# A change to a kernel

A Trainium2 kernel in Tile. Each change is traced through the code before it is run; then its result is given, and at the end why.

## The inputs

From the reference program:

~~~python
kernel_name = 'mk_xattn_ffn_d1_seqx_r2_36c7b2'
~~~

The reference program's inputs, by name, type and shape:

~~~text
x: float32 [32, 100, 512]
ctx_1024: float32 [32, 722, 512]
L0_xattn_WQ: float32 [512, 512]
L0_xattn_WK: float32 [512, 512]
L0_xattn_WV: float32 [512, 512]
L0_xattn_Wfc: float32 [512, 512]
L0_xattn_bfc: float32 [512]
L0_ffn_gate_w: float32 [16, 512]
L0_ffn_Wg: float32 [16, 1024, 512]
L0_ffn_Wu: float32 [16, 1024, 512]
L0_ffn_Wd: float32 [16, 512, 1024]
L0_ffn_Ws_g: float32 [1024, 512]
L0_ffn_Ws_u: float32 [1024, 512]
L0_ffn_Ws_d: float32 [512, 1024]
~~~

## The kernel

This version passes the check below.

~~~python
from contextlib import ExitStack, nullcontext
import concourse.bass as bass
import concourse.tile as tile
from concourse import mybir
from concourse._compat import with_exitstack
F32 = mybir.dt.float32
FR = mybir.dt.float32r
U32 = mybir.dt.uint32
AF = mybir.ActivationFunctionType
ALU = mybir.AluOpType
AX = mybir.AxisListType
PSUM = bass.MemoryType.PSUM
B, S, D, H, DK = 32, 100, 512, 16, 32
T = B * S
NE, CAP, FF = 16, 12, 1024
NC4 = D // 128
NFC = FF // 128
NSB = 8
SB = T // NSB
TCKW = dict(schedule_with_timeline_sim=True)
FB = dict(x1=6, xn=2, g=2, h=2)
KVB = [2, 2, 3, 3, 3, 3, 3, 3, 3]
KSTART = [sum(KVB[:j]) for j in range(len(KVB))]
KMAX = 384
KS = 1
FC_AT = 9
BUF = dict(cr=4, raw=6, cx=8, x=5, v=2, kk=2, kt=3, vt=2, q=3, p=5, pt=5, y=2, pj=2, sc=1, tr=2)
GROUPS = [3, 2, 3, 3, 3, 3, 3, 3, 2]
GMAX = 384
NSLOT = B * CAP
NST = NSLOT // 128
EPS = 1e-5
NEG = -3.0e38
ISCALE = 1.0 / (DK ** 0.5)
def f32(ap):
    return ap.bitcast(F32)
class Env:
    pass
def mm3(nc, out, terms, first=True, last=True, by_term=False):
    seq = [(t, p) for p in ((0, 0), (0, 1), (1, 0)) for t in terms]
    if by_term:
        seq = [(t, p) for t in terms for p in ((0, 0), (0, 1), (1, 0))]
    n = len(seq)
    for i, (t, (a, b)) in enumerate(seq):
        r = nc.tensor.matmul(out, t[0][a], t[1][b],
                             start=(first and i == 0), stop=(last and i == n - 1))
    return r.ins
def attention(tc, K, F):
    nc = tc.nc
    with ExitStack() as ctx, ExitStack() as kvctx:
        def pool(name, bufs, stack=ctx, **kw):
            return stack.enter_context(tc.tile_pool(name=name, bufs=bufs, **kw))
        wqp = pool("a_wq", 1)
        xn1 = pool("a_xn1", 1)
        ktp = pool("a_kt", BUF["kt"])
        qp = pool("a_q", BUF["q"])
        cst = pool("a_c", 1)
        stp = pool("a_st", 3)
        vp = pool("a_v", BUF["v"])
        pp = pool("a_p", BUF["p"])
        ptp = pool("a_pt", BUF["pt"])
        yp = pool("a_y", BUF["y"])
        wvp = pool("a_wv", 1, kvctx, side="right")
        vtp = pool("a_vt", BUF["vt"], kvctx, side="right")
        raw = pool("a_raw", BUF["raw"], kvctx, side="right")
        wkp = pool("a_wk", 1, kvctx, side="right")
        kkp = pool("a_kk", BUF["kk"], kvctx, side="right")
        crp = pool("a_cr", BUF["cr"], kvctx, side="right")
        cxp = pool("a_cx", BUF["cx"], kvctx, side="right")
        xp = pool("a_x", BUF["x"], kvctx, side="right")
        xnp = [pool("a_xn0", 1, kvctx, side="right"), xn1]
        scctx = ctx.enter_context(ExitStack())
        ps_kv = pool("a_kv", BUF["pj"], space=PSUM)
        ps_sc = pool("a_sc", BUF["sc"], scctx, space=PSUM, side="right")
        ps_ms = pool("a_ms", BUF["tr"], space=PSUM)
        mask = cst.tile([S, S], F32, name="mask")
        WH, WL = [], []
        for w, wpool in enumerate((wkp, wvp, wqp)):
            WH.append(wpool.tile([128, NC4, D], FR, name=f"wh{w}"))
            WL.append(wpool.tile([128, NC4, D], FR, name=f"wl{w}"))
        nsb = K.nsb
        def split(hi, lo, src, eng=None):
            nc.scalar.copy(hi, src)
            (eng or nc.vector).tensor_tensor(lo, src, f32(hi), ALU.subtract)
        def load_w(w, dk):
            r = raw.tile([128, D], F32, name="raw")
            nc.sync.dma_start(r, K.wA[w, :, dk, :])
            return r
        def split_w(w, dk, r):
            split(WH[w][:, dk, :], WL[w][:, dk, :], r)
        def load_wc(w, c):
            r = raw.tile([128, D], F32, name="raw")
            nc.sync.dma_start(r.rearrange("p (d n) -> p d n", d=NC4),
                              K.wA[w, :, :, c * 128:(c + 1) * 128])
            return r
        def split_wc(w, c, r, eng=None):
            cs = slice(c * 128, (c + 1) * 128)
            split(WH[w][:, :, cs], WL[w][:, :, cs], r.rearrange("p (d n) -> p d n", d=NC4), eng)
        cur = {}
        def ctx_load(j, d):
            t0, n = KSTART[j] * 128, KVB[j] * 128
            cr = crp.tile([128, KMAX], F32, name="cr")
            nc.sync.dma_start(cr[:, 0:n], K.ctxT[d, :, t0:t0 + n])
            cur["cr", j, d] = cr
        def ctx_split(j, d, eng=nc.gpsimd):
            n = KVB[j] * 128
            cr = cur.pop(("cr", j, d))
            h = cxp.tile([128, KMAX], FR, name="cxh")
            l = cxp.tile([128, KMAX], FR, name="cxl")
            nc.scalar.copy(h[:, 0:n], cr[:, 0:n])
            eng.tensor_tensor(l[:, 0:n], cr[:, 0:n], f32(h[:, 0:n]), ALU.subtract)
            cur.setdefault(("ch", j), []).append(h)
            cur.setdefault(("cl", j), []).append(l)
        def x_load(sb, b):
            if b == 0:
                cur["xh", sb] = xnp[sb % 2].tile([128, NC4, SB], FR, name="xnh")
                cur["xl", sb] = xnp[sb % 2].tile([128, NC4, SB], FR, name="xnl")
            xt = xp.tile([S, D], F32, name="xt")
            r0 = (sb * 4 + b) * S
            nc.sync.dma_start(xt, K.x[r0:r0 + S, :])
            cur["x", sb, b] = xt
        def x_stats(sb, b):
            st = stp.tile([S, 6], F32, name="bst")
            mv = stp.tile([S, 2], F32, name="mv")
            rs = stp.tile([S, 1], F32, name="rs")
            nc.vector.bn_stats(st, cur["x", sb, b])
            nc.vector.bn_aggr(mv, st)
            nc.gpsimd.tensor_scalar(rs, mv[:, 1:2], EPS, None, ALU.add)
            nc.gpsimd.tensor_tensor(rs, rs, K.nhalf[0:S, 0:1], ALU.pow)
            cur["mv", sb, b] = mv, rs
        def x_norm(sb, b):
            xt = cur["x", sb, b]
            mv, rs = cur["mv", sb, b]
            nc.vector.tensor_scalar(xt, xt, mv[:, 0:1], rs, ALU.subtract, ALU.mult)
        def x_turn(sb, b):
            xt = cur["x", sb, b]
            tp = ps_ms.tile([128, NC4, 128], F32, name="ms")
            for dk in range(NC4):
                nc.tensor.transpose(tp[:, dk, 0:S], xt[:, dk * 128:(dk + 1) * 128],
                                    K.ident[0:S, 0:S])
            cs = slice(b * S, (b + 1) * S)
            split(cur["xh", sb][:, :, cs], cur["xl", sb][:, :, cs], tp[:, :, 0:S])
        def vproj(j, i):
            ps = ps_kv.tile([128, D], F32, name="kv")
            cs = slice(i * 128, (i + 1) * 128)
            ch, cl = cur["ch", j], cur["cl", j]
            mm3(nc, ps, [((ch[d][:, cs], cl[d][:, cs]),
                          (WH[1][:, d, :], WL[1][:, d, :])) for d in range(NC4)],
                by_term=(j == 0))
            return ps
        def vkeep(j, i, ps):
            v = vtp.tile([128, D], F32, name="vt")
            nc.scalar.copy(v, ps)
            t0 = (KSTART[j] + i) * 128
            nc.sync.dma_start(K.vD[t0:t0 + 128, :], v)
        def kproj(j, c):
            n = KVB[j] * 128
            cs = slice(c * 128, (c + 1) * 128)
            ch, cl = cur["ch", j], cur["cl", j]
            pk = ps_kv.tile([128, D], F32, name="kv")
            mm3(nc, pk[:, 0:n], [((WH[0][:, d, cs], WL[0][:, d, cs]),
                                  (ch[d][:, 0:n], cl[d][:, 0:n])) for d in range(NC4)],
                by_term=(j == 0))
            return pk
        def kkeep(j, c, pk):
            t0, n = KSTART[j] * 128, KVB[j] * 128
            kk = kkp.tile([128, KMAX], F32, name="kk")
            nc.scalar.copy(kk[:, 0:n], pk[:, 0:n])
            nc.sync.dma_start(K.kD[:, c, t0:t0 + n], kk[:, 0:n])
        def kload(u):
            sb, c = divmod(u, NC4)
            kt = ktp.tile([128, SB], F32, name="kt")
            nc.sync.dma_start(kt, K.kD[:, c, sb * SB:(sb + 1) * SB])
            cur["k", u] = kt
        def vload(sb):
            v = vp.tile([S, 4, D], F32, name="v")
            nc.sync.dma_start(v, K.vD[sb * SB:(sb + 1) * SB, :].rearrange("(b s) d -> s b d", b=4))
            for b in range(4):
                cur["v", sb, b] = v[:, b, :]
        def qproj(u):
            sb, c = divmod(u, NC4)
            cs = slice(c * 128, (c + 1) * 128)
            nh, nl = cur["xh", sb], cur["xl", sb]
            pq = ps_kv.tile([128, D], F32, name="kv")
            mm3(nc, pq[:, 0:SB], [((WH[2][:, d, cs], WL[2][:, d, cs]),
                                   (nh[:, d, :], nl[:, d, :])) for d in range(NC4)])
            return pq
        def qkeep(u, pq):
            q = qp.tile([128, SB], F32, name="q")
            nc.scalar.copy(q, pq[:, 0:SB])
            cur["q", u] = q
        def scores(u):
            q, kt = cur["q", u], cur["k", u]
            sc = ps_sc.tile([S, 4, D], F32, name="sc")
            for b in range(4):
                cs = slice(b * S, (b + 1) * S)
                for h in range(4):
                    rows = slice(32 * h, 32 * h + 32)
                    nc.tensor.matmul(sc[:, h, cs], q[rows, cs], kt[rows, cs], start=True, stop=True)
            cur["sc", u] = sc
        def sm_max(u, hb):
            sc = cur["sc", u]
            p = pp.tile([S, 2, 4, S], F32, name="p")
            mx = stp.tile([S, 8], F32, name="mx")
            for bb in range(2):
                b = hb * 2 + bb
                cs = slice(b * S, (b + 1) * S)
                for h in range(4):
                    nc.vector.tensor_tensor_reduce(
                        out=p[:, bb, h, :], in0=sc[:, h, cs], in1=mask, scale=ISCALE,
                        scalar=NEG, op0=ALU.add, op1=ALU.max,
                        accum_out=mx[:, bb * 4 + h:bb * 4 + h + 1])
            pv = p.rearrange("p b h k -> p (b h) k")
            cur["p", u, hb] = p, pv, mx
        def sm_sub(u, hb):
            p, pv, mx = cur["p", u, hb]
            nc.gpsimd.tensor_tensor(pv, pv, mx[:, :, None].to_broadcast([S, 8, S]), ALU.subtract)
        def sm_exp(u, hb):
            pv = cur["p", u, hb][1]
            nc.scalar.activation(pv, pv, AF.Exp)
        def sm_sum(u, hb):
            p, pv, mx = cur["p", u, hb]
            sm = stp.tile([S, 8], F32, name="sm")
            nc.vector.tensor_reduce(sm, pv, AX.X, ALU.add)
            nc.vector.reciprocal(sm, sm)
            cur["sm", u, hb] = sm
        def sm_mul(u, hb):
            pv, sm = cur["p", u, hb][1], cur["sm", u, hb]
            nc.gpsimd.tensor_tensor(pv, pv, sm[:, :, None].to_broadcast([S, 8, S]), ALU.mult)
        def p_turn(u, b):
            p = cur["p", u, b // 2][0]
            tp = ps_ms.tile([128, NC4, 128], F32, name="ms")
            for h in range(4):
                nc.tensor.transpose(tp[0:S, h, 0:S], p[:, b % 2, h, :], K.ident[0:S, 0:S])
            cur["tp", u, b] = tp
        def p_keep(u, b):
            pt = ptp.tile([S, 4, S], F32, name="pt")
            nc.scalar.copy(pt, cur["tp", u, b][0:S, :, 0:S])
            cur["pt", u, b] = pt
        def values(u):
            sb, c = divmod(u, NC4)
            ys = ps_ms.tile([128, NC4, 128], F32, name="ms")
            for b in range(4):
                pt, v = cur["pt", u, b], cur["v", sb, b]
                for h in range(4):
                    d0 = c * 128 + 32 * h
                    nc.tensor.matmul(ys[32 * h:32 * h + 32, b, 0:S], v[:, d0:d0 + 32],
                                     pt[:, h, :], start=True, stop=True)
            cur["y", u] = ys
        def y_keep(u):
            sb, c = divmod(u, NC4)
            y = yp.tile([128, SB], F32, name="y")
            nc.scalar.copy(y.rearrange("p (b s) -> p b s", b=4), cur["y", u][:, :, 0:S])
            q = nc.scalar if u == nsb * NC4 - 1 else nc.sync
            q.dma_start(K.yD[c, :, sb * SB:(sb + 1) * SB], y)
        NU = nsb * NC4
        blocks = range(2, len(KVB))
        def prologue():
            nc.gpsimd.dma_start(mask, K.mask)
            wk = [load_wc(0, 0)]
            for d in range(NC4):
                ctx_load(0, d)
            wk += [load_wc(0, c) for c in range(1, NC4)]
            wv = [load_w(1, 0), load_w(1, 1)]
            split_wc(0, 0, wk[0])
            for d in range(NC4):
                ctx_split(0, d, nc.vector)
            wv.append(load_w(1, 2))
            for b in range(2):
                x_load(0, b)
            p0 = kproj(0, 0)
            split_wc(0, 1, wk[1])
            wv.append(load_w(1, 3))
            kkeep(0, 0, p0)
            p0 = kproj(0, 1)
            split_wc(0, 2, wk[2])
            split_wc(0, 3, wk[3])
            for b in range(2, 4):
                x_load(0, b)
            for d in range(NC4):
                ctx_load(1, d)
            wq = [load_wc(2, 0), load_wc(2, 1)]
            kkeep(0, 1, p0)
            p0 = kproj(0, 2)
            split_w(1, 0, wv[0])
            split_w(1, 1, wv[1])
            kkeep(0, 2, p0)
            p0 = kproj(0, 3)
            split_w(1, 2, wv[2])
            x_stats(0, 0)
            split_w(1, 3, wv[3])
            wq += [load_wc(2, 2), load_wc(2, 3)]
            kkeep(0, 3, p0)
            p0 = vproj(0, 0)
            x_norm(0, 0)
            x_stats(0, 1)
            x_stats(0, 2)
            x_norm(0, 1)
            x_stats(0, 3)
            for d in range(NC4):
                ctx_split(1, d, nc.vector)
            x_norm(0, 2)
            x_norm(0, 3)
            vkeep(0, 0, p0)
            p0 = vproj(0, 1)
            split_wc(2, 0, wq[0])
            for d in range(NC4):
                ctx_load(2, d)
            x_load(1, 0)
            vkeep(0, 1, p0)
            for c in range(NC4):
                kkeep(1, c, kproj(1, c))
                if c == 0:
                    for b in range(4):
                        x_turn(0, b)
                if c:
                    split_wc(2, c, wq[c], nc.gpsimd)
                    ctx_split(2, c - 1)
                else:
                    kload(0)
            ctx_load(3, 0)
            vkeep(1, 0, vproj(1, 0))
        with tc.manual_schedule():
            prologue()
            for u in range(NU):
                sb, c = divmod(u, NC4)
                mine, a, back = u < NU, u - 1, u - 2
                a = a if a >= 0 else None
                back = back if back >= 0 else None
                j, ck = divmod(u - KS, NC4)
                j += 2
                kv = mine and j in blocks
                vv = kv and ck < KVB[j]
                jn, d = divmod(u + NC4 - KS, NC4)
                jn += 2
                jl, dl = divmod(u + NC4 + 2 - KS, NC4)
                jl += 2
                xs = mine and sb + 1 < nsb
                end = u - (NU - 3)
                if mine:
                    if u > 0:
                        kload(u)
                    if jl in blocks and (jl, dl) != (3, 0):
                        ctx_load(jl, dl)
                    sn, bn = divmod(u + 5, NC4)
                    if sn < nsb:
                        x_load(sn, bn)
                if FC_AT <= u < FC_AT + NC4:
                    fr = load_w(3, u - FC_AT)
                if u == FC_AT + NC4:
                    F.load_consts()
                if end == 0:
                    F.chunk_load()
                    F.chunk_load()
                if end == 1:
                    pr.add(0)
                    pr.stats(0)
                    pr.rsqrt(0)
                if end == 2:
                    pr.add(2)
                    pr.stats(2)
                    pr.rsqrt(1)
                    pr.store(0)
                if a is not None:
                    scores(a)
                if u - 3 >= 0:
                    y_keep(u - 3)
                if a is not None:
                    sm_max(a, 0)
                    sm_sub(a, 0)
                    sm_max(a, 1)
                    sm_sub(a, 1)
                if end == 0:
                    pr.bias(0)
                if end == 1:
                    pr.bias(1)
                if end == 2:
                    pr.rsqrt(2)
                if mine:
                    qkeep(u, qproj(u))
                if a is not None:
                    sm_exp(a, 0)
                if end == 0:
                    pr.split_y(0)
                if back is not None:
                    p_turn(back, 0)
                    p_turn(back, 1)
                    p_keep(back, 0)
                    p_keep(back, 1)
                if xs:
                    x_stats(sb + 1, c)
                if end == 0:
                    pr.split_y(1)
                if end == 2:
                    pr.norm(1)
                if a is not None:
                    sm_exp(a, 1)
                    sm_sum(a, 0)
                    sm_mul(a, 0)
                if kv:
                    kkeep(j, ck, kproj(j, ck))
                if end == 1:
                    pr.fc(1)
                    pr.norm(0)
                    F.chunk_split(0, 0)
                if end == 2:
                    pr.turn(0)
                    pr.norm(2)
                if mine and c == 1:
                    vload(sb)
                if back is not None:
                    p_turn(back, 2)
                    p_turn(back, 3)
                    p_keep(back, 2)
                    p_keep(back, 3)
                if xs:
                    x_norm(sb + 1, c)
                if a is not None:
                    sm_sum(a, 1)
                    sm_mul(a, 1)
                if end == 0:
                    pr.split_y(2)
                if end == 1:
                    pr.bias(2, nc.vector)
                    pr.add(1)
                    pr.stats(1)
                if mine and jn in blocks:
                    ctx_split(jn, d)
                if FC_AT <= u < FC_AT + NC4:
                    F.fc_split(u - FC_AT, fr)
                if u == 0:
                    vkeep(1, 1, vproj(1, 1))
                if vv:
                    vkeep(j, ck, vproj(j, ck))
                if xs:
                    x_turn(sb + 1, c)
                if end == 0:
                    pr.fc(0)
                if end == 1:
                    pr.fc(2)
                if end == 2:
                    F.chunk_split(0, 1)
                    pr.turn(1)
                if back is not None:
                    values(back)
                if end == -1:
                    kvctx.close()
                    F.open_first()
                    pr = F.prep(0, lambda: ps_kv.tile([128, D], F32, name="kv"),
                                lambda: ps_ms.tile([128, NC4, 128], F32, name="ms"))
                    pr.load_y()
                    for i in range(pr.nt):
                        pr.load_x(i)
            last = NU - 1
            pr.store(1)
            scores(last)
            y_keep(last - 2)
            for hb in range(2):
                sm_max(last, hb)
                sm_sub(last, hb)
            for b in range(4):
                p_turn(last - 1, b)
                p_keep(last - 1, b)
            pr.turn(2)
            values(last - 1)
            for hb in range(2):
                sm_exp(last, hb)
                sm_sum(last, hb)
                sm_mul(last, hb)
                if hb == 0:
                    y_keep(last - 1)
                    pr.logits()
                    F.chunk_split(0, 2)
            pr.store(2)
            F.chunk_split(1)
            scctx.close()
            F.open_gu()
            F.begin(pr.done())
            pr.tokens()
            for b in range(4):
                p_turn(last, b)
                p_keep(last, b)
            F.begun()
            values(last)
            y_keep(last)
class FeedForward:
    def __init__(self, tc, K, top):
        self.tc, self.K, self.nc = tc, K, tc.nc
        self.starts = [sum(GROUPS[:g]) for g in range(len(GROUPS))]
        self.sw, self.raws, self.asked, self.nxt = {}, {}, 0, 0
        self.pend = self.late = None
        self.scat = {}
        def pool(name, bufs):
            return top.enter_context(tc.tile_pool(name=name, bufs=bufs, side="right"))
        wfp = pool("f_wf", 1)
        self.wfh = wfp.tile([128, NC4, D], FR, name="wfh")
        self.wfl = wfp.tile([128, NC4, D], FR, name="wfl")
        self.bfc = wfp.tile([128, D], F32, name="bfc")
        self.base = wfp.tile([128, 4], F32, name="base")
        self.gr = wfp.tile([128, NC4, NE], F32, name="gr")
        self.gw = wfp.tile([128, NC4, 64], FR, name="gw")
        self.LG = wfp.tile([128, T // 128, NE], F32, name="LG")
        self.stacks = [top.enter_context(ExitStack()) for _ in range(3)]
    def load_consts(self):
        nc, K, gw, gr = self.nc, self.K, self.gw, self.gr
        nc.sync.dma_start(self.bfc, K.bfc)
        nc.sync.dma_start(self.base, K.base)
        nc.sync.dma_start(gr, K.gwT)
        nc.gpsimd.memset(f32(gw), 0.0)
        nc.scalar.copy(gw[:, :, 0:NE], gr)
        nc.vector.tensor_tensor(gw[:, :, 32:32 + NE], gr, f32(gw[:, :, 0:NE]), ALU.subtract)
    def fc_split(self, d, r):
        nc = self.nc
        nc.scalar.copy(self.wfh[:, d, :], r)
        nc.vector.tensor_tensor(self.wfl[:, d, :], r, f32(self.wfh[:, d, :]), ALU.subtract)
    def pool(self, k, name, bufs, **kw):
        return self.stacks[k].enter_context(
            self.tc.tile_pool(name=name, bufs=bufs, reuse_waits="tile", **kw))
    def open_first(self):
        def pool(name, bufs):
            return self.pool(0, name, bufs, side="right")
        self.stp = pool("f_st", 4)
        self.bigp = pool("f_big", 2)
        self.yp = pool("f_y", 1)
        self.rawp = pool("f_raw", 2)
        self.x1p = pool("f_x1", FB["x1"])
        self.xnp = pool("f_xn", FB["xn"])
        self.wp = [pool("f_w0", 1), pool("f_w1", 1)]
        self.xtp = [pool("f_xt0", 1)]
        self.gp = pool("f_g", FB["g"])
        self.hp = pool("f_h", FB["h"])
    def open_gu(self):
        self.ps_gu = self.pool(1, "f_gu", 3, space=PSUM, side="right")
    def open_rest(self):
        def pool(name, bufs, **kw):
            return self.pool(2, name, bufs, **kw)
        self.wp += [pool(f"f_w{f}", 1) for f in range(2, NFC)]
        self.xtp.append(pool("f_xt1", 1))
        self.cst = pool("f_c", 1)
        self.ps_m = pool("f_m", 2, space=PSUM)
        self.ps_dn = pool("f_dn", 3, space=PSUM)
    def xt_tiles(self):
        p = self.xtp[self.nxt % 2]
        self.nxt += 1
        return (p.tile([128, NC4, GMAX], FR, name="xh"), p.tile([128, NC4, GMAX], FR, name="xl"))
    def chunk_load(self):
        n = self.asked
        if n < NFC * (self.K.ne + 2):
            self.raws[n] = self.rawp.tile([128, 3 * D], F32, name="wraw")
            e = n // NFC % (self.K.ne + 1)
            self.nc.sync.dma_start(self.raws[n], self.K.wE[e, n % NFC])
            self.asked += 1
    def chunk_split(self, n, part=None):
        nc, f = self.nc, n % NFC
        if n not in self.sw:
            hl = self.wp[f].tile([128, 2, 3 * D], FR, name=f"whl{f}")
            self.sw[n] = hl[:, 0, :], hl[:, 1, :]
        h, l = self.sw[n]
        r = self.raws[n]
        cs = slice(0, 3 * D) if part is None else slice(part * D, (part + 1) * D)
        nc.scalar.copy(h[:, cs], r[:, cs])
        nc.vector.tensor_tensor(l[:, cs], r[:, cs], f32(h[:, cs]), ALU.subtract)
        if part in (None, 2):
            self.chunk_load()
    def prep(self, g, pm=None, pt=None):
        if pm is None:
            pm = lambda: self.ps_m.tile([128, D], F32, name="m")
            pt = lambda: pm().rearrange("p (c t) -> p c t", c=NC4)
        return Prep(self, g, pm, pt)
    def gate_up(self, n, xh, xl, nt):
        return self.hidden(nt, *self.gate_up_mm(n, xh, xl, nt))
    def gate_up_mm(self, n, xh, xl, nt):
        nc, t = self.nc, nt * 128
        wh, wl = self.sw[n]
        pg = self.ps_gu.tile([128, D], F32, name="gu")
        pu = self.ps_gu.tile([128, D], F32, name="gu")
        for o, p in ((0, pg), (D, pu)):
            mm3(nc, p[:, 0:t], [((wh[:, o + d * 128:o + d * 128 + 128],
                                  wl[:, o + d * 128:o + d * 128 + 128]),
                                 (xh[:, d, 0:t], xl[:, d, 0:t])) for d in range(NC4)])
        return pg, pu, wh, wl
    def hidden(self, nt, pg, pu, wh, wl):
        nc, t = self.nc, nt * 128
        g = self.gp.tile([128, GMAX], F32, name="g")
        nc.scalar.activation(g[:, 0:t], pg[:, 0:t], AF.Gelu)
        nc.vector.tensor_tensor(g[:, 0:t], g[:, 0:t], pu[:, 0:t], ALU.mult)
        hh = self.hp.tile([128, GMAX], FR, name="hh")
        hl = self.hp.tile([128, GMAX], FR, name="hl")
        nc.scalar.copy(hh[:, 0:t], g[:, 0:t])
        nc.vector.tensor_tensor(hl[:, 0:t], g[:, 0:t], f32(hh[:, 0:t]), ALU.subtract)
        return hh, hl, wh, wl
    def down(self):
        if not self.pend:
            return
        acc, f, nt, sink, (hh, hl, wh, wl) = self.pend
        self.pend = None
        for i in range(nt):
            cs = slice(i * 128, (i + 1) * 128)
            if f == 0:
                acc.append(self.ps_dn.tile([128, D], F32, name="dn"))
            mm3(self.nc, acc[i], [((hh[:, cs], hl[:, cs]), (wh[:, 2 * D:], wl[:, 2 * D:]))],
                first=(f == 0), last=(f == NFC - 1))
            if f == NFC - 1:
                sink(i, acc[i])
    def begin(self, ready):
        self.ready = {0: ready}
        xh, xl, x1s = ready
        self.started = self.gate_up_mm(0, xh, xl, GROUPS[0])
    def begun(self):
        self.started = self.hidden(GROUPS[0], *self.started)
    def job(self, e, xh, xl, nt, sink, mid, post):
        acc = []
        for f in range(NFC):
            if self.started:
                parts, self.started = self.started, None
            else:
                parts = self.gate_up(e * NFC + f, xh, xl, nt)
            for p in mid.get(f, []):
                p()
            self.down()
            self.pend = acc, f, nt, sink, parts
            for p in post.get(f, []):
                p()
    def run(self):
        self.open_rest()
        ng = len(GROUPS) - 1
        def at(d, f, *calls):
            d.setdefault(f, []).extend(calls)
        for g in range(ng):
            mid, post = {}, {}
            if g == 0:
                for f in range(NFC - 2):
                    at(post, f, lambda f=f: self.chunk_split(f + 2))
            if g + 1 < ng:
                p = self.prep(g + 1)
                z = 0
                if g + 2 == ng:
                    z = 2
                    q = Late(self, ng)
                    at(post, 0, q.split_y)
                    at(mid, 1, lambda: q.fc(0))
                    at(mid, 2, lambda: q.fc(1))
                    for i in range(q.nt):
                        at(post, 1 + i, lambda q=q, i=i: q.ln(i))
                        at(post, 2 + i, lambda q=q, i=i: q.store(i))
                        at(mid, 3 + i, lambda q=q, i=i: q.turn(i))
                    at(mid, 5, q.logits)
                    at(post, 5, q.tokens)
                at(post, z, p.load_y, *[lambda i=i: p.load_x(i) for i in range(p.nt)])
                at(post, z + 1, *[lambda i=i: p.bias(i) for i in range(p.nt)])
                at(post, z + 1, p.split_y)
                for i in range(p.nt):
                    f = z + 2 + i
                    at(mid, f, lambda p=p, i=i: p.fc(i))
                    at(post, f, lambda p=p, i=i: p.ln(i))
                    at(post, min(f + 1, 7), lambda p=p, i=i: p.store(i))
                    at(mid, min(f + 2, 7), lambda p=p, i=i: p.turn(i))
                if z == 0:
                    at(mid, 7, p.logits)
                    at(post, 7, p.tokens)
            if g + 3 == ng:
                q = Late(self, ng)
                at(post, 6, q.load_y)
                at(post, 7, q.bias)
            if g == ng - 1:
                r = self.route = Route(self)
                at(mid, 0, p.logits)
                at(post, 0, p.tokens, lambda: Route.softmax(self))
                at(mid, 1, lambda: r.turn(0, 12))
                at(mid, 2, lambda: r.turn(12, 12), lambda: r.turn(24, 1))
                at(post, 2, r.load)
                at(post, 3, *[lambda j=j: r.top(j) for j in range(4)], r.exchange)
                at(mid, 5, r.slots)
                at(post, 5, lambda: self.gather(0, r))
                for i in range(NST):
                    at(mid, 7, lambda i=i: self.gturn(0, i))
                for f in range(1, NFC):
                    at(post, f, lambda f=f: self.chunk_split(NFC + f - 1))
            xh, xl, x1s = self.ready.pop(g)
            self.job(0, xh, xl, GROUPS[g], self.shared_sink(self.starts[g], x1s), mid, post)
            if g + 1 < ng:
                self.ready[g + 1] = p.done()
        for e in range(self.K.ne):
            mid, post = {}, {}
            if e + 1 < self.K.ne:
                at(post, 0, lambda: self.gather(e + 1, r))
                for i in range(NST):
                    at(mid, 3 + i, lambda i=i: self.gturn(e + 1, i))
            else:
                at(post, 0, self.late.load)
            at(post, 0, lambda: self.chunk_split(NFC * (e + 2) - 1))
            for f in range(1, NFC):
                at(post, f, lambda f=f: self.chunk_split(NFC * (e + 2) + f - 1))
            xh, xl = self.xg
            self.job(e + 1, xh, xl, NST, self.expert_sink(e), mid, post)
        q, ne = self.late, self.K.ne
        xh, xl = self.xg
        self.job(ne + 1, xh, xl, q.nt, q.sink, {},
                 {0: [lambda: self.chunk_split(NFC * (ne + 2) - 1)], 5: [q.load_out]})
        self.down()
    def shared_sink(self, t0, x1s):
        def sink(i, ps):
            self.nc.vector.tensor_tensor(x1s[i], ps, x1s[i], ALU.add)
            self.nc.sync.dma_start(self.K.out[(t0 + i) * 128:(t0 + i + 1) * 128, :], x1s[i])
        return sink
    def gather(self, e, r):
        nc = self.nc
        self.gx = self.bigp.tile([128, NST, D], F32, name="big")
        for j in range(NST):
            i = e * NST + j
            nc.gpsimd.indirect_dma_start(
                out=self.gx[:, j, :], out_offset=None, in_=self.K.xn,
                in_offset=bass.IndirectOffsetOnAxis(ap=r.isl[:, i:i + 1], axis=0))
    def gturn(self, e, j):
        nc = self.nc
        if j == 0:
            self.xg = self.xt_tiles()
        xh, xl = self.xg
        tp = self.ps_m.tile([128, D], F32, name="m")
        for d in range(NC4):
            nc.tensor.transpose(tp[:, d * 128:(d + 1) * 128],
                                self.gx[:, j, d * 128:(d + 1) * 128], self.K.ident)
        tv = tp.rearrange("p (c t) -> p c t", c=NC4)
        cs = slice(j * 128, (j + 1) * 128)
        nc.scalar.copy(xh[:, :, cs], tv)
        nc.vector.tensor_tensor(xl[:, :, cs], tv, f32(xh[:, :, cs]), ALU.subtract)
    def expert_sink(self, e):
        nc, tc, scat, r = self.nc, self.tc, self.scat, self.route
        def sink(j, ps):
            i = e * NST + j
            o = self.x1p.tile([128, D], F32, name="x1")
            nc.scalar.activation(o, ps, AF.Copy, scale=r.wsl[:, i:i + 1])
            ins = nc.gpsimd.indirect_dma_start(
                out=self.K.out, out_offset=bass.IndirectOffsetOnAxis(ap=r.isl[:, i:i + 1], axis=0),
                in_=o, in_offset=None, compute_op=ALU.add).ins
            for x in scat.get(e, []):
                tc.declare_no_dep(ins, x, reason="one expert's slots are different tokens")
            for x in scat.get(e - 1, []):
                tc.add_manual_dep(ins, x.name, mybir.DependencyInfo(
                    mybir.DependencyClass.Sync, mybir.DependencyReason.DATA))
            scat.setdefault(e, []).append(ins)
        return sink
class Prep:
    def __init__(self, F, g, pm, pt):
        self.F, self.pm, self.pt = F, pm, pt
        self.t0, self.nt = F.starts[g], GROUPS[g]
        self.xb, self.ps, self.mv, self.xn = {}, {}, {}, {}
        self.xh = None
    def load_y(self):
        F, n, t0 = self.F, self.nt * 128, self.t0
        self.yr = F.bigp.tile([128, NC4, GMAX], F32, name="big")
        F.nc.sync.dma_start(self.yr[:, :, 0:n],
                            F.K.yD[:, :, t0 * 128:t0 * 128 + n].rearrange("c p t -> p c t"))
    def split_y(self, i=None):
        nc, yr, n = self.F.nc, self.yr, self.nt * 128
        if not i:
            self.yh = self.F.yp.tile([128, NC4, GMAX], FR, name="yh")
            self.yl = self.F.yp.tile([128, NC4, GMAX], FR, name="yl")
        cs = slice(0, n) if i is None else slice(i * 128, (i + 1) * 128)
        nc.scalar.copy(self.yh[:, :, cs], yr[:, :, cs])
        nc.vector.tensor_tensor(self.yl[:, :, cs], yr[:, :, cs], f32(self.yh[:, :, cs]), ALU.subtract)
    def rows(self, i):
        return slice((self.t0 + i) * 128, (self.t0 + i + 1) * 128)
    def load_x(self, i):
        self.xb[i] = self.F.x1p.tile([128, D], F32, name="x1")
        self.F.nc.sync.dma_start(self.xb[i], self.F.K.x[self.rows(i), :])
    def bias(self, i, eng=None):
        (eng or self.F.nc.gpsimd).tensor_tensor(self.xb[i], self.xb[i], self.F.bfc, ALU.add)
    def fc(self, i):
        F, cs = self.F, slice(i * 128, (i + 1) * 128)
        self.ps[i] = self.pm()
        mm3(F.nc, self.ps[i], [((self.yh[:, d, cs], self.yl[:, d, cs]),
                                (F.wfh[:, d, :], F.wfl[:, d, :])) for d in range(NC4)])
    def add(self, i):
        self.F.nc.vector.tensor_tensor(self.xb[i], self.ps.pop(i), self.xb[i], ALU.add)
    def stats(self, i):
        F, nc = self.F, self.F.nc
        st = F.stp.tile([128, 6], F32, name="bst")
        mv = F.stp.tile([128, 2], F32, name="mv")
        nc.vector.bn_stats(st, self.xb[i])
        nc.vector.bn_aggr(mv, st)
        self.mv[i] = mv
    def rsqrt(self, i):
        F, nc = self.F, self.F.nc
        rs = F.stp.tile([128, 1], F32, name="rs")
        nc.gpsimd.tensor_scalar(rs, self.mv[i][:, 1:2], EPS, None, ALU.add)
        nc.gpsimd.tensor_tensor(rs, rs, F.K.nhalf[:, 0:1], ALU.pow)
        self.mv[i] = self.mv[i], rs
    def norm(self, i):
        F, nc = self.F, self.F.nc
        mv, rs = self.mv[i]
        xn = F.xnp.tile([128, D], F32, name="xn")
        nc.vector.tensor_scalar(xn, self.xb[i], mv[:, 0:1], rs, ALU.subtract, ALU.mult)
        self.xn[i] = xn
    def ln(self, i):
        self.add(i)
        self.stats(i)
        self.rsqrt(i)
        self.norm(i)
    def store(self, i):
        self.F.nc.sync.dma_start(self.F.K.xn[self.rows(i), :], self.xn[i])
    def turn(self, i):
        F, nc, cs = self.F, self.F.nc, slice(i * 128, (i + 1) * 128)
        if self.xh is None:
            self.xh, self.xl = F.xt_tiles()
        tv = self.pt()
        for d in range(NC4):
            nc.tensor.transpose(tv[:, d, :], self.xn[i][:, d * 128:(d + 1) * 128], F.K.ident)
        nc.scalar.copy(self.xh[:, :, cs], tv)
        nc.vector.tensor_tensor(self.xl[:, :, cs], tv, f32(self.xh[:, :, cs]), ALU.subtract)
    def logits(self):
        F, nc, n = self.F, self.F.nc, self.nt * 128
        lg = self.pm()
        for t, xx in enumerate((self.xh, self.xl)):
            for d in range(NC4):
                nc.tensor.matmul(lg[0:64, 0:n], F.gw[:, d, :], xx[:, d, 0:n],
                                 start=(t == 0 and d == 0), stop=(t == 1 and d == NC4 - 1))
        lt = F.yp.tile([NE, D], F32, name="so")
        nc.scalar.copy(lt[:, 0:n], lg[32:32 + NE, 0:n])
        nc.vector.tensor_tensor(lt[:, 0:n], lt[:, 0:n], lg[0:NE, 0:n], ALU.add)
        self.lt = lt
    def tokens(self):
        F, nc, nt, t0 = self.F, self.F.nc, self.nt, self.t0
        tk = self.pm()
        for i in range(nt):
            nc.tensor.transpose(tk[:, i * NE:(i + 1) * NE], self.lt[:, i * 128:(i + 1) * 128],
                                F.K.ident[0:NE, 0:NE])
        nc.vector.tensor_copy(F.LG[:, t0:t0 + nt, :],
                              tk[:, 0:nt * NE].rearrange("p (i e) -> p i e", e=NE))
    def done(self):
        return self.xh, self.xl, [self.xb[i] for i in range(self.nt)]
class Late(Prep):
    def __init__(self, F, g):
        if F.late is None:
            F.late = self
            m = lambda: F.ps_m.tile([128, D], F32, name="m")
            super().__init__(F, g, m, lambda: m().rearrange("p (c t) -> p c t", c=NC4))
        else:
            self.__dict__ = F.late.__dict__
    def load_y(self):
        F = self.F
        super().load_y()
        x = F.bigp.tile([128, NC4, GMAX], F32, name="big").rearrange("p c t -> p (c t)")
        for i in range(self.nt):
            self.xb[i] = x[:, i * D:(i + 1) * D]
            F.nc.sync.dma_start(self.xb[i], F.K.x[self.rows(i), :])
    def bias(self):
        for i in range(self.nt):
            super().bias(i)
    def store(self, i):
        super().store(i)
        self.F.nc.sync.dma_start(self.F.K.out[self.rows(i), :], self.xb[i])
    def tokens(self):
        super().tokens()
        n = self.nt * 128
        for k, t in enumerate((self.xh, self.xl)):
            self.F.nc.sync.dma_start(self.F.K.xT[k], f32(t[:, :, 0:n]))
    def load(self):
        F, n = self.F, self.nt * 128
        F.xg = F.xt_tiles()
        for k, t in enumerate(F.xg):
            F.nc.sync.dma_start(f32(t[:, :, 0:n]), F.K.xT[k])
    def load_out(self):
        F = self.F
        self.o = []
        for i in range(self.nt):
            o = F.x1p.tile([128, D], F32, name="x1")
            F.nc.sync.dma_start(o, F.K.out[self.rows(i), :])
            self.o.append(o)
    def sink(self, i, ps):
        F = self.F
        F.nc.vector.tensor_tensor(self.o[i], ps, self.o[i], ALU.add)
        F.nc.sync.dma_start(F.K.out[self.rows(i), :], self.o[i])
class Route:
    def __init__(self, F):
        self.F, self.nc = F, F.nc
    @staticmethod
    def softmax(F):
        nc, LG, NT = F.nc, F.LG, T // 128
        sm = F.cst.tile([128, 2, NT], F32, name="rsm")
        nc.vector.tensor_reduce(sm[:, 0], LG, AX.X, ALU.max)
        nc.vector.tensor_tensor(LG, LG, sm[:, 0, :, None].to_broadcast([128, NT, NE]), ALU.subtract)
        nc.scalar.activation(LG, LG, AF.Exp)
        nc.vector.tensor_reduce(sm[:, 1], LG, AX.X, ALU.add)
        nc.vector.reciprocal(sm[:, 1], sm[:, 1])
        nc.vector.tensor_tensor(LG, LG, sm[:, 1, :, None].to_broadcast([128, NT, NE]), ALU.mult)
    def turn(self, b0, nb):
        F, nc = self.F, self.nc
        so = F.bigp.tile([128, NC4, GMAX], F32, name="big").rearrange("p c t -> p (c t)")
        for t0 in range(0, nb, 4):
            nt = min(4, nb - t0)
            tb = F.ps_m.tile([128, D], F32, name="m")
            for i in range(nt):
                nc.tensor.transpose(tb[0:NE, i * 128:(i + 1) * 128], F.LG[:, b0 + t0 + i, :],
                                    F.K.ident)
            nc.vector.tensor_copy(so[0:NE, t0 * 128:(t0 + nt) * 128], tb[0:NE, 0:nt * 128])
        nc.sync.dma_start(F.K.sD[:, b0 * 128:(b0 + nb) * 128], so[0:NE, 0:nb * 128])
    def load(self):
        F, nc = self.F, self.nc
        sc = F.bigp.tile([128, NC4, GMAX], F32, name="big")
        self.sv, self.s2 = sc[:, :, 0:S], sc[:, :, S:2 * S]
        nc.sync.dma_start(self.sv, F.K.sD.rearrange("e (b t) -> (e b) t", t=S)
                          .rearrange("(p j) t -> p j t", j=4))
        self.v8 = F.cst.tile([128, 4, 16], F32, name="v8")
        self.i8 = F.cst.tile([128, 4, 16], U32, name="i8")
    def top(self, j):
        nc, v8, i8, sv, s2 = self.nc, self.v8, self.i8, self.sv, self.s2
        nc.vector.max(v8[:, j, 0:8], sv[:, j, :])
        nc.vector.max_index(i8[:, j, 0:8], v8[:, j, 0:8], sv[:, j, :])
        nc.vector.match_replace(s2[:, j, :], v8[:, j, 0:8], sv[:, j, :], -1.0)
        nc.vector.max(v8[:, j, 8:16], s2[:, j, :])
        nc.vector.max_index(i8[:, j, 8:16], v8[:, j, 8:16], s2[:, j, :])
    def exchange(self):
        F, nc = self.F, self.nc
        pk = F.cst.tile([128, 2, 4, CAP], F32, name="pk")
        nc.vector.tensor_copy(pk[:, 0], self.v8[:, :, 0:CAP])
        nc.vector.tensor_copy(pk[:, 1], self.i8[:, :, 0:CAP])
        nc.vector.tensor_tensor(pk[:, 1], pk[:, 1],
                                F.base[:, :, None].to_broadcast([128, 4, CAP]), ALU.add)
        nc.sync.dma_start(F.K.rD.rearrange("t (p s) -> p t s", p=128),
                          pk.rearrange("p t j c -> p t (j c)"))
        self.rr = F.cst.tile([NE * NST, 2, 128], F32, name="rr")
        nc.sync.dma_start(self.rr, F.K.rD.rearrange("t (i l) -> i t l", l=128))
    def slots(self):
        F, nc, n = self.F, self.nc, NE * NST
        ps = F.ps_m.tile([128, D], F32, name="m")
        for t in range(2):
            nc.tensor.transpose(ps[:, t * n:(t + 1) * n], self.rr[:, t, :], F.K.ident[0:n, 0:n])
        self.wsl = F.cst.tile([128, n], F32, name="wsl")
        self.isl = F.cst.tile([128, n], U32, name="isl")
        nc.vector.tensor_copy(self.wsl, ps[:, 0:n])
        nc.vector.tensor_copy(self.isl, ps[:, n:2 * n])
@with_exitstack
def tile_kernel(ctx, tc, x, ctxT, wA, wE, bfc, gwT, ident, mask, base, out):
    nc = tc.nc
    K = Env()
    K.nsb, K.ne = NSB, NE
    K.x, K.ctxT, K.wA, K.wE, K.bfc, K.gwT, K.mask, K.base, K.out = \
        x, ctxT, wA, wE, bfc, gwT, mask, base, out
    dram = ctx.enter_context(tc.tile_pool(name="dram", bufs=1, space=bass.MemoryType.DRAM))
    K.kD = dram.tile([128, NC4, T], F32, name="kD")
    K.vD = dram.tile([T, D], F32, name="vD")
    K.yD = dram.tile([NC4, 128, T], F32, name="yD")
    K.xn = dram.tile([T, D], F32, name="xnD")
    K.xT = dram.tile([2, 128, NC4, GROUPS[-1] * 128], F32, name="xTD")
    K.sD = dram.tile([NE, T], F32, name="sD")
    K.rD = dram.tile([2, NE * NSLOT], F32, name="rD")
    top = ctx.enter_context(tc.tile_pool(name="top", bufs=1))
    K.ident = top.tile([128, 128], F32, name="ident")
    K.nhalf = top.tile([128, 4], F32, name="nhalf")
    nc.scalar.dma_start(K.ident, ident)
    nc.vector.memset(K.nhalf, -0.5)
    F = FeedForward(tc, K, ctx)
    attention(tc, K, F)
    E = mybir.EngineType
    with tc.manual_schedule(engines={E.PE, E.Activation, E.DVE, E.SP}):
        F.run()
def kernel(**inputs):
    import numpy as np
    import concourse.bacc as bacc
    from concourse.bass_utils import run_bass_kernel_spmd
    g = {k: np.asarray(v) for k, v in inputs.items()}
    a, m = "L0_xattn_", "L0_ffn_"
    def kxm(w):
        return w.T.reshape(NC4, 128, -1).transpose(1, 0, 2)
    def chunks(wg, wu, wd):
        parts = []
        for w in (wg, wu):
            t = w.reshape(NFC, 128, NC4, 128).transpose(0, 3, 2, 1)
            parts.append(t.reshape(NFC, 128, D))
        parts.append(wd.T.reshape(NFC, 128, D))
        return np.concatenate(parts, axis=2)
    wE = [chunks(g[m + "Ws_g"], g[m + "Ws_u"], g[m + "Ws_d"])]
    for e in range(NE):
        wE.append(chunks(g[m + "Wg"][e], g[m + "Wu"][e], g[m + "Wd"][e]))
    ctx = g["ctx_1024"][:, :S]
    rows = np.arange(128)[:, None] * 4 + np.arange(4)[None, :]
    arrays = {
        "x": g["x"].reshape(T, D),
        "ctxT": ctx.reshape(T, NC4, 128).transpose(1, 2, 0),
        "wA": np.stack([kxm(g[a + n]) for n in ("WK", "WV", "WQ", "Wfc")]),
        "wE": np.stack(wE),
        "bfc": np.broadcast_to(g[a + "bfc"], (128, D)),
        "gwT": kxm(g[m + "gate_w"]),
        "ident": np.eye(128, dtype=np.float32),
        "mask": np.where(np.tril(np.ones((S, S), bool)), 0.0, -1e30).astype(np.float32),
        "base": ((rows % B) * S).astype(np.float32),
    }
    arrays = {k: np.ascontiguousarray(v) for k, v in arrays.items()}
    nc = bacc.Bacc("TRN2", target_bir_lowering=False, num_devices=1)
    args = [nc.dram_tensor(k, list(v.shape), F32, kind="ExternalInput").ap() for k, v in arrays.items()]
    args.append(nc.dram_tensor("out_0_dram", [T, D], F32, kind="ExternalOutput").ap())
    with tile.TileContext(nc, **TCKW) as tc:
        tile_kernel(tc, *args)
    r = run_bass_kernel_spmd(nc, [arrays], core_ids=[0])
    return r.results[0]["out_0_dram"].reshape(B, S, D)
~~~

## The check

Each version is built for the chip and then run in the instruction-level simulator with its race detector on. The run must end, and the outputs must be finite and agree with the reference within bounds. A version can fail by a data race, a semaphore race, a deadlock, NaN or inf, wrong values, a read of memory that it has not written, or a refusal by the build. The simulator fills memory that was never written with NaN and refuses most reads of bytes that still belong to an earlier tile. Tile gives a tile its slot at its first write; tiles of one tag take their slots in the order in which the code first writes them, while other ready work may be reordered; a deadlock over slots is found when the kernel is built. The race detector takes semaphore waits and drains, with what follows from them, as order. Queue order serves between TensorE's matmuls and transposes, except in the row-tile case below; on another engine it does not order a compute instruction's write after an earlier compute instruction's read, whatever the distance. It also counts as data races, when nothing orders them, two engines on one PSUM bank and 32-partition quadrant, reads included; two matmuls from different row tiles of one tiling mode into one bank and quadrant; and two Pool instructions in which different Q7 cores both read or both write the same 16 partitions, the cores being counted from each operand's start partition. A wait on an engine's compute instruction covers its earlier compute instructions. Most reads of SBUF or PSUM bytes last written under another tensor's name are refused, padding included.

## Change 1, to the kernel above

~~~diff
--- before.py
+++ after.py
@@ -635,17 +635,16 @@
                 p = self.prep(g + 1)
                 z = 0
                 if g + 2 == ng:
-                    z = 2
-                    q = Late(self, ng)
-                    at(post, 0, q.split_y)
-                    at(mid, 1, lambda: q.fc(0))
-                    at(mid, 2, lambda: q.fc(1))
+                    z = 1
+                    q = self.late
                     for i in range(q.nt):
-                        at(post, 1 + i, lambda q=q, i=i: q.ln(i))
-                        at(post, 2 + i, lambda q=q, i=i: q.store(i))
-                        at(mid, 3 + i, lambda q=q, i=i: q.turn(i))
-                    at(mid, 5, q.logits)
-                    at(post, 5, q.tokens)
+                        at(mid, i, lambda i=i: q.fc(i))
+                        at(post, i, lambda i=i: q.ln(i))
+                        at(post, 1 + i, lambda i=i: q.store(i))
+                        at(mid, 2 + i, lambda i=i: q.turn(i))
+                    at(post, 3, q.keep)
+                    at(mid, 4, q.logits)
+                    at(post, 4, q.tokens)
                 at(post, z, p.load_y, *[lambda i=i: p.load_x(i) for i in range(p.nt)])
                 at(post, z + 1, *[lambda i=i: p.bias(i) for i in range(p.nt)])
                 at(post, z + 1, p.split_y)
@@ -659,16 +658,18 @@
                     at(mid, 7, p.logits)
                     at(post, 7, p.tokens)
             if g + 3 == ng:
-                q = Late(self, ng)
-                at(post, 6, q.load_y)
-                at(post, 7, q.bias)
+                q = self.late = Late(self, ng)
+                at(post, 5, q.load_y)
+                at(post, 6, q.bias)
+                at(post, 7, q.split_y)
             if g == ng - 1:
                 r = self.route = Route(self)
                 at(mid, 0, p.logits)
                 at(post, 0, p.tokens, lambda: Route.softmax(self))
-                at(mid, 1, lambda: r.turn(0, 12))
-                at(mid, 2, lambda: r.turn(12, 12), lambda: r.turn(24, 1))
-                at(post, 2, r.load)
+                at(mid, 1, lambda: r.turn(0, 8))
+                at(post, 1, lambda: r.turn(8, 4, True), lambda: r.turn(12, 4))
+                at(mid, 2, lambda: r.turn(16, 8, True))
+                at(post, 2, lambda: r.turn(24, 1, True), r.load)
                 at(post, 3, *[lambda j=j: r.top(j) for j in range(4)], r.exchange)
                 at(mid, 5, r.slots)
                 at(post, 5, lambda: self.gather(0, r))
@@ -831,12 +832,8 @@
         return self.xh, self.xl, [self.xb[i] for i in range(self.nt)]
 class Late(Prep):
     def __init__(self, F, g):
-        if F.late is None:
-            F.late = self
-            m = lambda: F.ps_m.tile([128, D], F32, name="m")
-            super().__init__(F, g, m, lambda: m().rearrange("p (c t) -> p c t", c=NC4))
-        else:
-            self.__dict__ = F.late.__dict__
+        m = lambda: F.ps_m.tile([128, D], F32, name="m")
+        super().__init__(F, g, m, lambda: m().rearrange("p (c t) -> p c t", c=NC4))
     def load_y(self):
         F = self.F
         super().load_y()
@@ -850,8 +847,12 @@
     def store(self, i):
         super().store(i)
         self.F.nc.sync.dma_start(self.F.K.out[self.rows(i), :], self.xb[i])
-    def tokens(self):
-        super().tokens()
+    def turn(self, i):
+        if i == 0:
+            self.xh, self.xl = self.F.xt_tiles()
+            self.F.nxt -= 1
+        super().turn(i)
+    def keep(self):
         n = self.nt * 128
         for k, t in enumerate((self.xh, self.xl)):
             self.F.nc.sync.dma_start(self.F.K.xT[k], f32(t[:, :, 0:n]))
@@ -874,6 +875,7 @@
 class Route:
     def __init__(self, F):
         self.F, self.nc = F, F.nc
+        self.so = None
     @staticmethod
     def softmax(F):
         nc, LG, NT = F.nc, F.LG, T // 128
@@ -884,17 +886,23 @@
         nc.vector.tensor_reduce(sm[:, 1], LG, AX.X, ALU.add)
         nc.vector.reciprocal(sm[:, 1], sm[:, 1])
         nc.vector.tensor_tensor(LG, LG, sm[:, 1, :, None].to_broadcast([128, NT, NE]), ALU.mult)
-    def turn(self, b0, nb):
+    def turn(self, b0, nb, store=False):
         F, nc = self.F, self.nc
-        so = F.bigp.tile([128, NC4, GMAX], F32, name="big").rearrange("p c t -> p (c t)")
-        for t0 in range(0, nb, 4):
-            nt = min(4, nb - t0)
+        if self.so is None:
+            self.so = F.bigp.tile([128, NC4, GMAX], F32, name="big").rearrange("p c t -> p (c t)")
+            self.at = b0
+        for t0 in range(b0, b0 + nb, 4):
+            nt = min(4, b0 + nb - t0)
+            o = (t0 - self.at) * 128
             tb = F.ps_m.tile([128, D], F32, name="m")
             for i in range(nt):
-                nc.tensor.transpose(tb[0:NE, i * 128:(i + 1) * 128], F.LG[:, b0 + t0 + i, :],
-                                    F.K.ident)
-            nc.vector.tensor_copy(so[0:NE, t0 * 128:(t0 + nt) * 128], tb[0:NE, 0:nt * 128])
-        nc.sync.dma_start(F.K.sD[:, b0 * 128:(b0 + nb) * 128], so[0:NE, 0:nb * 128])
+                nc.tensor.transpose(tb[0:NE, i * 128:(i + 1) * 128], F.LG[:, t0 + i, :], F.K.ident)
+            nc.vector.tensor_copy(self.so[0:NE, o:o + nt * 128], tb[0:NE, 0:nt * 128])
+        if store:
+            n = b0 + nb - self.at
+            nc.sync.dma_start(F.K.sD[:, self.at * 128:(self.at + n) * 128],
+                              self.so[0:NE, 0:n * 128])
+            self.so = None
     def load(self):
         F, nc = self.F, self.nc
         sc = F.bigp.tile([128, NC4, GMAX], F32, name="big")
~~~

### Trace

1. The diff, hunk by hunk.
- Hunk 1 (job g=6): `z` goes from 2 to 1. Late's `fc`, `ln`, `store` and `turn` each move one step earlier. `keep` is new at post 3, and logits and tokens move to step 4. Touches `ps_m` tag "m", tags "xn", "xh", "xl", "yh", "yl", "so", "big", "x1".
- Hunk 2 (jobs g=5 and g=7): Late's `load_y` moves to post 5, `bias` to post 6, `split_y` to post 7. The `r.turn` calls are cut into five pieces. Touches "big", "m", `sD`.
- Hunk 3: Late is constructed once.
- Hunk 4: `Late.turn` allocates `xt_tiles()` and does `nxt -= 1`. The `xT` store moves into `keep`.
- Hunks 5 and 6: `Route.so` persists across calls and is stored on `store=True`.

2. Numbers. `len(GROUPS)` is 9, so ng=8. Late is group 8, with nt=2 and t0=23. Prep 7 has nt=3. Inside `job`, step f is emitted as gate_up(f), mid[f], down(f-1), post[f].

3. Events of job 6 after the change, with q for Late and p for Prep 7.
- mid0: q.fc0. post0: q.ln0.
- mid1: q.fc1. post1: q.store0, q.ln1, p.load_y, p.load_x 0..2.
- mid2: q.turn0. post2: q.store1, p.bias, p.split_y.
- mid3: q.turn1, p.fc0. post3: q.keep, p.ln0.
- mid4: q.logits, p.fc1. post4: q.tokens, p.store0, p.ln1.
- mid5: p.fc2, p.turn0. mid6: p.turn1. mid7: p.turn2. Stores fall at post5 and post6.
- With z=1, `if z == 0` is skipped, and p.logits stays at mid0 of job 7.

4. Does the change shift the parity of the xt pools? `xt_tiles` takes `self.xtp[self.nxt % 2]` and increments. Groups 0 to 6 each allocate once at their turn(0), so group g sits in pool g%2. Group 6 is in pool 0, and nxt=7 afterwards.
- Before: q.turn0 took pool 1 (nxt 8). p.turn0 took pool 0, but fell at mid `min(2+2+0+2,7)`=6, ahead of gate_up(7), which still reads group 6 in pool 0.
- That would be a slot cycle in passing code, so the count needs a recheck.

5. The recheck. Before the change, the post6 and post7 lists of g=5 hold bound methods of the real Late, whose `xh` is None at q.turn0.
- The lambdas `lambda i=i: p.load_x(i)` bind late but run within the same trip.
- `Prep.turn` allocates when `self.xh is None`. In the passing code q.turn0 therefore takes pool 7%2=1, and p.turn0 takes pool 8%2=0 at mid6.
- Both pools are opened with bufs 1, and "xh" of group 6 is read by gate_up(7) later on TensorE.
- p.turn0's ScalarE copy into the new `xh` waits for that release. Gate_up(7) needs a "gu" slot. With 3 slots, pg7 reuses pu5's slot and pu7 reuses pg6's slot, which gelu6 frees. Both releases are emitted before mid6.
- TensorE order before gate_up(7) is the turn0 transposes (an "m" slot), then down(5), whose inputs come from hidden(5).
- None of these needs the blocked copy, and hidden(7) comes after it. Step 4's cycle does not exist, so the passing code is consistent.

6. After the change, q.turn0 takes pool 1 and nxt returns to 7. `super().turn` finds `xh` set and allocates nothing. Pool 1 last held group 5, whose readers are gate_up(7) of job 5 and its logits in job 4, all emitted earlier.
- p.turn0 at mid5 takes pool 1 again (nxt 8). The readers of q's tiles are `keep` (post3) and `logits` (mid4), both ahead of mid5.
- `keep` reads columns 0:256, written by turn0 (mid2) and turn1 (mid3).
- The later `Late.load` allocates fresh tiles from `xT`, so the slot handover closes.
- gturn(0) at job 7 mid7 takes pool 0, free since job 6. gturn(1) takes pool 1 in the job of expert 0, after job 7's readers. Alternation continues through `late.load`.

7. Tag "big", two slots. In job 5 the sequence is A=yr6 (post0, read at post1), B=yrL and C=xL (post5). C reuses A's slot, which is free.
- D=yr7 (job 6 post1) reuses B's slot, last read by q.split_y at job 5 post7.
- xL is read until q.store1 at post2 of job 6.
- In job 7, E=so (mid1) reuses C's slot and F=so (post1) reuses D's slot. G=so (post2) reuses E's slot, stored at post1. `sc` reuses F's slot, stored at mid2. `gx` reuses G's slot, stored at post2.
- Every predecessor's last reader is emitted before the successor's first write.

8. Tags "yh" and "yl", one slot each. Prep 6's fc calls are at mid2 to mid4 of job 5, before q.split_y at post7. q.fc0 and q.fc1 at mid0 and mid1 precede p.split_y at post2. `split_y()` writes 0:256 for q, which covers fc's slices. q.bias (post6) follows q.load_y and precedes q.add.

9. Tag "xn", two slots. Job 5 allocates a0, a1, a2 at post2 to post4, last read by turn at mid4, mid5 and mid6.
- q.xn0 and q.xn1 reuse a1 and a2, both free.
- p.xn0 (post3) reuses q.xn0, stored at post1 and turned at mid2.
- p.xn1 (post4) reuses q.xn1, stored at post2 and turned at mid3.
- p.xn2 (post5) reuses p.xn0, stored at post4 and turned at mid5.

10. Tag "m", two banks.
- In job 6 the order is q.fc0 (read post0), q.fc1 (post1), turn0, turn1, p.fc0 (post3), lg, p.fc1 (post4), tk, p.fc2 (post5), and the turns.
- tk at post4 reuses lg's bank, which is read at mid4. p.fc2 reuses p.fc1's bank, read at post4. p.turn0 reuses tk's bank.
- At job 6 mid0, q.fc0 follows job 5's lg and tk and reuses lg's bank, already read.
- No allocation waits on a reader that is emitted later.

11. Tag "x1", six slots. Prep 7's loads at post1 reuse group 5's tiles, which are released by the sink inside `down()` at f=0 of job 6. That sink is emitted before post0, so the slots are ready. Tag "so": q.lt (mid4) is consumed at post4, before p.logits in job 7.

12. `Route.turn` by hand.
- (0,8): at=0, t0=0 and 4, o=0 and 512.
- (8,4,True): o=1024, n=12. It stores `sD[:, 0:1536]` from 1536 written columns, exactly 4×384.
- (12,4): new tile, at=12, o=0.
- (16,8,True): o=512 and 1024, n=12, giving `sD[:, 1536:3072]`.
- (24,1,True): nt=1, n=1, giving `sD[:, 3072:3200]`.
- All 3200 columns are stored before `r.load`. `LG` blocks 23 and 24 come from q.tokens in job 6, blocks 20 to 22 from p.tokens at post0, and both precede softmax.

13. Closure binding. `lambda i=i: q.fc(i)` binds `q` late. In g=6, `g + 3 == ng` is false, so `q` stays `self.late` during the job. Engines, operands and pool sizes are as before, and no space is added.

14. Weighing. Slots, indices and first writes close in every place traced. The riskiest new access is p.turn0 writing pool 1's `xh` and `xl` while `keep`'s DMA and q.logits read the earlier tiles. `at(post, 3, q.keep)` and `at(mid, 4, q.logits)` precede mid5, so the slot release orders it without a cycle. The forecast is a pass.

Verdict before the run: it passes the check (chance of passing: 88 in 100).

### Result

The version passed the check. It also gave the right result on a Trainium2 chip.

## Why change 1 passed

A near version deadlocked:

~~~text
DeadlockException: Deadlock detected!
Tile xh_9077 (needed by I-9084, InstTensorCopy from kernel.py::810) is waiting for a slot of tag 'xh' (without tag= or offset=, a tile's tag is its name) of pool 'f_xt0' (bufs=1); all of that tag's slots are held by xh_8468.
Tile m_9152 (needed by I-9153, InstMatmult from kernel.py::809) is waiting for a slot of tag 'm' (without tag= or offset=, a tile's tag is its name) of pool 'f_m' (bufs=2); all of that tag's slots are held by m_9079, m_9086.
If the tiles on a line above must be live at the same time, raise bufs= for their tag or give some of them another tag.
  line 996, in kernel: with tile.TileContext(nc, **TCKW) as tc:
~~~

From that version to this one:

~~~diff
--- before.py
+++ after.py
@@ -848,4 +848,9 @@
         super().store(i)
         self.F.nc.sync.dma_start(self.F.K.out[self.rows(i), :], self.xb[i])
+    def turn(self, i):
+        if i == 0:
+            self.xh, self.xl = self.F.xt_tiles()
+            self.F.nxt -= 1
+        super().turn(i)
     def keep(self):
         n = self.nt * 128
~~~

The fragile place is the pair of one-slot pools behind `xt_tiles`, picked by `self.xtp[self.nxt % 2]`. In job 6, group 6's `xh` and `xl` sit in `f_xt0` until gate_up(7) has read them, and `nxt` is 7. `Late.turn` takes pool 7%2=1, and `self.F.nxt -= 1` returns the count to 7. Prep 7's turn(0), at mid5 since z=1, then also takes `f_xt1`, whose readers `keep` (post3) and `logits` (mid4) come earlier.

Without the override, Prep 7 gets pool 0. The message shows it: xh_9077 waits for `f_xt0`, held by xh_8468, likely group 6's tile. The waiting copy keeps its "m" tile (likely m_9079), and mid5's other "m" tile (likely m_9086) stays held. So m_9152, likely turn(1) at mid6, has no slot. Its transposes precede gate_up(7) in the TensorE order under `manual_schedule`, so xh_8468 is never released. The build finds the cycle and gives no program.

The rule comes from the code and the message: a slot's last reader must not queue behind work that waits for that slot. The original kernel also put Prep 7 in pool 0. There z=2 placed turn(0) at mid6 and the later turns at mid7, after gate_up(7).

The trace in hindsight. Step 6 decided it: `nxt` returns to 7, Prep 7 takes pool 1, and `keep` and `logits` precede mid5. The near version confirms that this was the access at risk.

Step 3 is false at "mid5: p.fc2, p.turn0". The loop over `i` appends turn(0) to mid5 at i=0 and fc(2) at i=2, so p.turn0 comes first. Step 10 carries the same order; p.turn0 and p.fc2 take the banks of tk and p.fc1. Both banks are read at post4, so the conclusion of step 10 stands.

Step 5 argued from engine order about the original kernel only. Its count of the "gu" slots holds, but its TensorE order before gate_up(7) leaves out p.fc(2), which stands at mid6 after turn0 and takes the second "m" slot; it does not need the blocked copy either. That the kernel was built settles the slot questions of steps 7 to 11.

To carry over. When a change adds an allocation to pools that alternate by a counter, or moves one earlier, recount which pool each later tile gets. Then check that the previous holder's last reader is not queued behind work that waits for that slot.
